# A change to a kernel

A Trainium2 kernel in raw Bass. Each change is traced through the code before it is run; then its result is given, and at the end why.

## The inputs

From the reference program:

~~~python
kernel_name = 'mk_adaln_attn_ffn_d1_seqx_r8_e46ab3'
~~~

The reference program's inputs, by name, type and shape:

~~~text
x: float32 [32, 32, 512]
itok_B_0_15: int32 [32]
L0_cond_weights: float32 [16, 32, 32]
L0_attn_wq: float32 [512, 4096]
L0_attn_wk: float32 [512, 1024]
L0_attn_wv: float32 [512, 1024]
L0_attn_wo: float32 [4096, 512]
L0_cond2_weights: float32 [16, 32, 32]
L0_ffn_qweight: float32 [512, 512]
L0_ffn_weight_scale: float32 []
L0_ffn_bias: float32 [512]
~~~

## The kernel

This version passes the check below. Parts that the changes do not touch are left out, as marked.

~~~python
from contextlib import ExitStack
import numpy as np
import concourse.bass as bass
from concourse import mybir
F32 = mybir.dt.float32
F32R = mybir.dt.float32r
BF16 = mybir.dt.bfloat16
I32 = mybir.dt.int32
ALU = mybir.AluOpType
ACT = mybir.ActivationFunctionType
AX_X = mybir.AxisListType.X
P = 128
BATCH, T, HID = 32, 32, 512
HEADS, KV, HD = 32, 8, 128
CONDS = 16
REP = HEADS // KV
ROWS = BATCH * T
TILES = ROWS // P
BPT = P // T
KC = HID // P
HALF = ROWS // 2
TPU = TILES // 2
BPU = HALF // T
ITEMS = 1 + REP
SCALE = 1.0 / float(np.sqrt(HD))
MASKED = -1.0e30
FP8_MAX = 448.0
EXP_BITS = 0x7F800000
HALF_BIT = 0x00400000
SHIFT = float(2 ** 20)
LEAST = 1.5 * 2.0 ** 14
C_COS, C_SIN, C_SVAL, C_CSEL, C_BLOCK, C_IDENT, C_TRI, C_ONE = 0, 32, 64, 68, 100, 104, 232, 360
C_WIDTH = C_ONE + P
V_LATE = 4
BY_POOL = (1, 3)
BIAS_ROWS = 33
ITEM_BANK = [0, 1, 2, 0, 1]
def constant_table():
# ... lines 39 to 47 left out
    emb = np.concatenate([freqs, freqs], axis=-1)
    sign = np.where(np.arange(HD) < HD // 2, -1.0, 1.0).astype(np.float32)
    part = np.arange(P)
    table = np.zeros((P, C_WIDTH), np.float32)
# ... lines 52 to 60 left out
def build(nc, x, itok, cond_w, wq, wk, wv, wo, cond2_w, qweight, w_scale, bias, consts, out):
    with ExitStack() as ctx:
        def sb(name, shape, dt=F32):
            return ctx.enter_context(nc.sbuf_tensor(name, shape, dt))
        def sem(name):
            return ctx.enter_context(nc.semaphore(name))
# ... lines 67 to 71 left out
        hT_hi = sb("hT_hi", [P, KC, ROWS], F32R)
        hT_lo = sb("hT_lo", [P, KC, ROWS], F32R)
        v_all = sb("v_all", [P, TILES, KV * HD])
        wq_hi = sb("wq_hi", [P, KC, REP * HD], F32R)
        wq_lo = sb("wq_lo", [P, KC, REP * HD], F32R)
        wk_hi = sb("wk_hi", [P, KC, HD], F32R)
        wk_lo = sb("wk_lo", [P, KC, HD], F32R)
        wo_hi = sb("wo_hi", [P, REP, HID], F32R)
        wo_lo = sb("wo_lo", [P, REP, HID], F32R)
        raw_q = sb("raw_q", [P, KC, REP * HD])
        raw_k = sb("raw_k", [P, KC, HD])
        raw_o = sb("raw_o", [P, REP, HID])
        o_hi = sb("o_hi", [P, TPU, REP * P], F32R)
        o_lo = sb("o_lo", [P, TPU, REP * P], F32R)
        q_rot = sb("q_rot", [P, REP, HALF])
        k_rot = sb("k_rot", [P, HALF])
        q_cos = [sb(f"q_cos{i}", [P, HALF]) for i in range(2)]
        q_swap = [sb(f"q_swap{i}", [P, HALF]) for i in range(2)]
        s_nat = sb("s_nat", [P, TPU * REP, T])
        s_exp = sb("s_exp", [P, TPU * REP, T])
        p_tr = sb("p_tr", [P, TPU * REP, T])
        s_max = sb("s_max", [P, TPU * REP])
        s_sum = sb("s_sum", [P, TPU * REP])
        s_rec = sb("s_rec", [P, TPU * REP])
        pb_hi = sb("pb_hi", [P, TPU * REP, BPT, T], F32R)
        pb_lo = sb("pb_lo", [P, TPU * REP, BPT, T], F32R)
        v_hi = sb("v_hi", [P, TPU, HD], F32R)
        v_lo = sb("v_lo", [P, TPU, HD], F32R)
        wbd2 = sb("wbd2", [P, TILES, BPT, T])
        tok_i = sb("tok_i", [P, BATCH], I32)
        tok_f = sb("tok_f", [P, BATCH])
        tok_eq = sb("tok_eq", [P, 4, BATCH])
        w8 = sb("w8", [P, KC, HID], BF16)
        wsc = sb("wsc", [P, 1])
        y_max = sb("y_max", [P, TILES])
        f_max = sb("f_max", [P, TILES])
        col = sb("col", [P, 12])
        row = sb("row", [1, 4])
        ones_r = sb("ones_r", [BIAS_ROWS, P], F32R)
        bank = [ctx.enter_context(nc.psum_tensor(f"bank{i}", [P, 512], F32)) for i in range(8)]
        q_ps = bank[0:3]
        s_ps = bank[3]
        o_ps = bank[4:6]
        w_ps = bank[6:8]
        sel_ps = [s_ps, o_ps[0]]
        dma_const, dma_x, dma_cond, dma_wv, dma_ffn = (sem(n) for n in ("dma_const", "dma_x0", "dma_cond", "dma_wv", "dma_ffn"))
        dma_x = [dma_x] + [sem(f"dma_x{i}") for i in range(1, TILES // 2)]
        dma_qk, dma_o, dma_out = sem("dma_qk"), sem("dma_o"), sem("dma_out")
        const_done, ones_zeroed, warm_done = sem("const_done"), sem("ones_zeroed"), sem("warm_done")
        tok_step, wc_step, sel_lhs, sel_lhs_pool = sem("tok_step"), sem("wc_step"), sem("sel_lhs"), sem("sel_lhs_pool")
        sel_mm, wbd_done = sem("sel_mm"), sem("wbd_done")
        h_mm, h_hi_done, h_lo_done = sem("h_mm"), sem("h_hi_done"), sem("h_lo_done")
        wv_hi_done, wv_lo_done, v_mm, v_copied = sem("wv_hi_done"), sem("wv_lo_done"), sem("v_mm"), sem("v_copied")
        w8_scaled, w8_step, wT_mm, wT_done = sem("w8_scaled"), sem("w8_step"), sem("wT_mm"), sem("wT_done")
        qk_hi_done, qk_lo_done, wo_hi_done, wo_lo_done = (sem(n) for n in ("qk_hi_done", "qk_lo_done", "wo_hi_done", "wo_lo_done"))
        proj_mm, swap_done, rope_mul, rope_done = sem("proj_mm"), sem("swap_done"), sem("rope_mul"), sem("rope_done")
        scores_mm, soft_step, exp_done = sem("scores_mm"), sem("soft_step"), sem("exp_done")
        p_hi_done, p_lo_done, v_hi_done, v_lo_done = (sem(n) for n in ("p_hi_done", "p_lo_done", "v_hi_done", "v_lo_done"))
        pv_mm, o_hi_done, o_lo_done, wo_mm, acc_done = (sem(n) for n in ("pv_mm", "o_hi_done", "o_lo_done", "wo_mm", "acc_done"))
        y_mm, y_copied, y_amax, tail_mm, tail_vec = (sem(n) for n in ("y_mm", "y_copied", "y_amax", "tail_mm", "tail_vec"))
        y_div_done, y_exp_done, y8_magic, y8_sum, y8_done = (
            sem(n) for n in ("y_div_done", "y_exp_done", "y8_magic", "y8_sum", "y8_done"))
        bias_step, bias_done, bias_hi_done = (sem(n) for n in ("bias_step", "bias_done", "bias_hi_done"))
        f_mm, f_amax, f_kept, f_step, f_div_done, f_clip, f_back, result, result_pool = (
            sem(n) for n in ("f_mm", "f_amax", "f_kept", "f_step", "f_div_done", "f_clip", "f_back", "result", "result_pool"))
        x_rows = x.rearrange("(j b) c h -> j (b c) h", b=BPT)
        out_rows = out.rearrange("(j b) c h -> j (b c) h", b=BPT)
        wq_v = wq.rearrange("(c p) n -> p c n", p=P)
        wk_v = wk.rearrange("(c p) n -> p c n", p=P)
# ... lines 141 to 166 left out
        f_div = lambda t: v_all[:, t, HID:2 * HID]
        f_keep = v_all[:, 0, 0:HID]
        by_t = lambda a: a.rearrange("p (b t) -> p b t", t=T)
        y_t = lambda t: (raw_q if t < TPU else raw_o)[:, t % TPU, :]
        y_sum = [flat(p_tr), flat(s_nat)]
        tmp_scaled = [s_nat[:].rearrange("p a t -> p (a t)"), s_exp[:].rearrange("p a t -> p (a t)")]
        tmp_sum = p_tr[:].rearrange("p a t -> p (a t)")
        def select_pair(eng, i):
            eq_b = tok_eq[:, :, 2 * i * BPT:2 * (i + 1) * BPT].unsqueeze(3).broadcast_to([P, 4, 2 * BPT, T])
            return eng.tensor_tensor(selector[i], eq_b, csel_b, ALU.mult)
        block = ctx.enter_context(nc.Block())
        @block.sync
        def _(sp):
            sp.dma_start(tok_i[:], itok.unsqueeze(0).broadcast_to([P, BATCH])).then_inc(dma_cond, 16)
            sp.dma_start(wcond[:, :, 0:T], cond_v).then_inc(dma_cond, 16)
            sp.dma_start(wcond[:, :, T:2 * T], cond2_v).then_inc(dma_cond, 16)
            sp.dma_start(cst[:], consts).then_inc(dma_const, 16)
            sp.dma_start(wsc[:], w_scale.broadcast_to([P, 1])).then_inc(dma_cond, 16)
            for t in range(0, TILES, 2):
                sp.dma_start(xacc[:, t:t + 2, :], x_rows[t:t + 2].rearrange("t p h -> p t h")).then_inc(dma_x[t // 2], 16)
                if t == 0:
                    sp.dma_start(raw_o[:], wv_v[:, :, 0:512]).then_inc(dma_wv, 16)
            sp.wait_ge(dma_wv, 16)
            sp.dma_start(raw_q[:], wv_v[:, :, 512:1024]).then_inc(dma_wv, 16)
            sp.dma_start(raw_k[:], wk_v[:, :, 0:HD]).then_inc(dma_qk, 16)
            sp.dma_start(q_rot[:], qw_v).then_inc(dma_ffn, 16)
            def load_weights(g):
                if isinstance(g, int) and g == 0:
                    sp.wait_ge(wv_lo_done, 2 * KC)
                else:
                    sp.wait_ge(qk_lo_done, g * ITEMS)
                    sp.dma_start(raw_k[:], wk_v[:, :, bass.ds(g * HD, HD)]).then_inc(dma_qk, 16)
                sp.dma_start(raw_q[:], wq_v[:, :, bass.ds(g * REP * HD, REP * HD)]).then_inc(dma_qk, 16)
                if not (isinstance(g, int) and g == 0):
                    sp.wait_ge(wo_lo_done, g * REP)
                sp.dma_start(raw_o[:], wo_v[:, bass.ds(g * REP, REP), :]).then_inc(dma_o, 16)
            load_weights(0)
            with sp.Fori(1, KV) as g:
                load_weights(g)
            sp.wait_ge(qk_lo_done, KV * ITEMS)
            sp.dma_start(bias_row, bias.unsqueeze(0).broadcast_to([BIAS_ROWS, HID])).then_inc(dma_ffn, 16)
            for t in range(TILES):
                if t in BY_POOL:
                    sp.wait_ge(result_pool, BY_POOL.index(t) + 1)
                else:
                    sp.wait_ge(result, t + 1 - sum(p < t for p in BY_POOL))
                sp.dma_start(out_rows[t], xacc[:, t, :]).then_inc(dma_out, 16)
            sp.wait_ge(dma_out, 16 * TILES)
        @block.gpsimd
        def _(pool):
            pool.memset(pb_hi[:].bitcast(F32), 0.0)
            pool.memset(pb_lo[:].bitcast(F32), 0.0).then_inc(const_done, 1)
            def qk_lo(g):
                for k in range(ITEMS):
                    pool.wait_ge(qk_hi_done, g * ITEMS + k + 1)
                    raw, hi, lo = ((raw_k[:], wk_hi[:], wk_lo[:]) if k == 0 else
                                   (w[:, :, (k - 1) * HD:k * HD] for w in (raw_q, wq_hi, wq_lo)))
                    pool.tensor_tensor(lo, raw, hi.bitcast(F32), ALU.subtract).then_inc(qk_lo_done, 1)
            def wo_lo_split(g, heads):
                for h in heads:
                    pool.wait_ge(wo_hi_done, g * REP + h + 1)
                    pool.tensor_tensor(wo_lo[:, h, :], raw_o[:, h, :], wo_hi[:, h, :].bitcast(F32),
                                       ALU.subtract).then_inc(wo_lo_done, 1)
            def v_low(g, r):
                u = 2 * g + r
                pool.wait_ge(v_hi_done, u + 1)
                pool.tensor_tensor(v_lo[:], v_all[:, r * TPU:(r + 1) * TPU, bass.ds(g * HD, HD)],
                                   v_hi[:].bitcast(F32), ALU.subtract).then_inc(v_lo_done, 1)
            def rope_add(g, r, k):
                n = 2 * ITEMS * g + ITEMS * r + k
                b = (ITEMS * r + k) % 2
                pool.wait_ge(rope_mul, n + 1)
                if not (isinstance(g, int) and 2 * g + r == 0):
                    pool.wait_ge(scores_mm, 2 * g + r)
                else:
                    pool.wait_ge(w8_step, 3 * KC)
                dst = k_rot[:] if k == 0 else q_rot[:, k - 1, :]
                pool.tensor_tensor(dst, q_cos[b][:], q_swap[b][:], ALU.add).then_inc(rope_done, 1)
            pool.wait_ge(tok_step, 2)
            for i in (1, 3):
                select_pair(pool, i).then_inc(sel_lhs_pool, 1)
            for c in range(2 * KC):
                raw, hi, lo = ((raw_o, wo_hi, wo_lo) if c < KC else (raw_q, o_hi, o_lo))
                pool.wait_ge(wv_hi_done, c + 1)
                pool.tensor_tensor(lo[:, c % KC, :], raw[:, c % KC, :], hi[:, c % KC, :].bitcast(F32),
                                   ALU.subtract).then_inc(wv_lo_done, 1)
            qk_lo(0)
            wo_lo_split(0, range(REP))
            def stage(cur, split_wo=None, split_qk=None):
                if split_wo is not None:
                    wo_lo_split(split_wo, range(0, 2))
                rope_add(*cur, 0)
                if split_wo is not None:
                    wo_lo_split(split_wo, range(2, 4))
                for k in range(1, ITEMS):
                    rope_add(*cur, k)
                if split_qk is not None:
                    qk_lo(split_qk)
                v_low(*cur)
            stage((0, 0))
            stage((0, 1), split_qk=1)
            with pool.Fori(1, KV - 1) as g:
                stage((g, 0))
                stage((g, 1), split_wo=g, split_qk=g + 1)
            stage((KV - 1, 0))
            stage((KV - 1, 1), split_wo=KV - 1)
            for i, t in enumerate(BY_POOL):
                pool.wait_ge(f_back, i + 1)
                pool.tensor_tensor(xacc[:, t, :], f_div(t), xacc[:, t, :], ALU.add).then_inc(result_pool, 1)
        @block.scalar
        def _(act):
            act.wait_ge(dma_cond, 64)
            act.activation(wc_part[0], wcond, ACT.Copy).then_inc(wc_step, 1)
            for i in (1, 2):
                act.wait_ge(wc_step, 2 * i)
                act.activation(wc_part[i], wc_rest, ACT.Copy).then_inc(wc_step, 1)
            act.wait_ge(dma_const, 16)
            act.activation(ident_bf[:], ident, ACT.Copy).then_inc(const_done, 1)
            act.activation(tri_bf[:], cst[:, C_TRI:C_TRI + P], ACT.Copy).then_inc(const_done, 1)
            act.activation(pos_bf[:], cst[:, C_IDENT:C_IDENT + T].unsqueeze(1).broadcast_to([P, TPU * REP, T]),
                           ACT.Copy).then_inc(const_done, 1)
            def h_high(t):
                act.wait_ge(h_mm, t + 1)
                act.activation(hT_hi[:, :, t * P:(t + 1) * P], q_ps[t % 3][:].rearrange("p (c r) -> p c r", c=KC),
                               ACT.Copy).then_inc(h_hi_done, 1)
            def wv_high(c):
                raw, hi = (raw_o, wo_hi) if c < KC else (raw_q, o_hi)
                act.wait_ge(dma_wv, 16 if c < KC else 32)
                act.activation(hi[:, c % KC, :], raw[:, c % KC, :], ACT.Copy).then_inc(wv_hi_done, 1)
            for c in range(KC):
                wv_high(c)
# ... lines 298 to 301 left out
            for c in range(KC):
                act.wait_ge(dma_ffn, 16)
                if c >= 2:
                    act.wait_ge(w8_step, 3 * (c - 1))
                act.activation(tmp_scaled[c % 2], q_rot[:, c, :], ACT.Copy, scale=SHIFT).then_inc(w8_scaled, 1)
            def qk_high(g, items):
                act.wait_ge(dma_qk, 32 * (g + 1))
                for k in items:
                    if not (isinstance(g, int) and g == 0):
                        act.wait_ge(proj_mm, 2 * ITEMS * g - ITEMS + k + 1)
                    raw, hi = ((raw_k[:], wk_hi[:]) if k == 0 else
                               (w[:, :, (k - 1) * HD:k * HD] for w in (raw_q, wq_hi)))
                    act.activation(hi, raw, ACT.Copy).then_inc(qk_hi_done, 1)
            def wo_high(g, heads):
                act.wait_ge(dma_o, 16 * (g + 1))
                if isinstance(g, int) and g == 0:
                    act.wait_ge(v_mm, TILES)
                else:
                    act.wait_ge(wo_mm, 2 * TPU * g)
                for h in heads:
                    act.activation(wo_hi[:, h, :], raw_o[:, h, :], ACT.Copy).then_inc(wo_hi_done, 1)
            def swap(g, r, k):
                n = 2 * ITEMS * g + ITEMS * r + k
                b = (ITEMS * r + k) % 2
                act.wait_ge(proj_mm, n + 1)
                if not (isinstance(g, int) and 2 * g + r == 0 and k < 2):
                    act.wait_ge(rope_done, n - 1)
                ps = q_ps[ITEM_BANK[k]]
                act.activation(q_swap[b][0:P // 2, :], ps[P // 2:P, :], ACT.Copy)
                act.activation(q_swap[b][P // 2:P, :], ps[0:P // 2, :], ACT.Copy).then_inc(swap_done, 1)
            def v_high(g, r):
                u = 2 * g + r
                if not (isinstance(g, int) and u == 0):
                    act.wait_ge(pv_mm, TPU * u)
                else:
                    act.wait_ge(v_copied, 2 * TILES)
                act.activation(v_hi[:], v_all[:, r * TPU:(r + 1) * TPU, bass.ds(g * HD, HD)],
                               ACT.Copy).then_inc(v_hi_done, 1)
            def exponent(g, r):
                u = 2 * g + r
                act.wait_ge(soft_step, 7 * u + 3)
                act.activation(s_exp[:], s_nat[:], ACT.Exp, scale=SCALE).then_inc(exp_done, 1)
            def p_high(g, r):
                u = 2 * g + r
                act.wait_ge(soft_step, 7 * u + 7)
                if isinstance(g, int) and u == 0:
                    act.wait_ge(const_done, 4)
                else:
                    act.wait_ge(pv_mm, TPU * u)
                for b in range(BPT):
                    s = slice(T * b, T * b + T)
                    act.activation(pb_hi[s, :, b, :], p_tr[s, :, :], ACT.Copy).then_inc(p_hi_done, 1)
            def o_high(g, r, j):
                u = 2 * g + r
                act.wait_ge(pv_mm, TPU * u + j + 1)
                if not (isinstance(g, int) and u == 0):
                    act.wait_ge(wo_mm, TPU * u - TPU + j + 1)
                elif j == 0:
                    act.wait_ge(v_mm, 2 * TILES)
                act.activation(o_hi[:, j, :], o_ps[j % 2][:], ACT.Copy).then_inc(o_hi_done, 1)
            qk_high(0, range(ITEMS))
            wo_high(0, range(REP))
            def stage(cur, last, split_wo=None, split_qk=None, early_scores=False):
                if split_wo is not None:
                    wo_high(split_wo, range(0, 2))
                swap(*cur, 0)
                if split_wo is not None:
                    wo_high(split_wo, range(2, 4))
                swap(*cur, 1)
                swap(*cur, 2)
                if last is not None:
                    o_high(*last, 0)
                swap(*cur, 3)
                if last is not None:
                    o_high(*last, 1)
                swap(*cur, 4)
                if split_qk is not None:
                    qk_high(split_qk, range(0, 2))
                if last is not None:
                    o_high(*last, 2)
                if split_qk is not None:
                    qk_high(split_qk, range(2, 4))
                if last is not None and not early_scores:
                    o_high(*last, 3)
                if split_qk is not None:
                    qk_high(split_qk, range(4, 5))
                if last is not None:
                    v_high(*cur)
                exponent(*cur)
                if early_scores:
                    o_high(*last, 3)
                p_high(*cur)
                if last is None:
                    v_high(*cur)
            stage((0, 0), None)
            stage((0, 1), (0, 0), split_qk=1)
            with act.Fori(1, KV - 1) as g:
                stage((g, 0), (g - 1, 1))
                stage((g, 1), (g, 0), split_wo=g, split_qk=g + 1)
            stage((KV - 1, 0), (KV - 2, 1))
            stage((KV - 1, 1), (KV - 1, 0), split_wo=KV - 1, early_scores=True)
            def y_copy(t):
                act.wait_ge(y_mm, t + 1)
                if t == 0:
                    act.wait_ge(qk_lo_done, KV * ITEMS)
                    act.wait_ge(wo_lo_done, KV * REP)
                if t >= TILES - 2:
                    act.wait_ge(y_amax, t + 1)
                act.activation(y_t(t), q_ps[t % 3][:], ACT.Copy).then_inc(y_copied, 1)
            last = (KV - 1, 1)
            for t in range(TPU - 1):
# ... lines 413 to 421 left out
            for h in range(2):
                act.wait_ge(wT_mm, h + 1)
                src = o_ps[h][:].bitcast(BF16).rearrange("p (a c o) -> p a c o", a=2, c=KC)
                for i in range(2):
                    dst = wT[i][:, :, 2 * h * P:2 * (h + 1) * P].rearrange("p c (a o) -> p a c o", a=2)
                    act.activation(dst, src[:, :, 2 * i:2 * (i + 1), :], ACT.Copy).then_inc(wT_done, 1)
            y_copy(TPU + 3)
            for t in range(TILES):
                if t == 0:
                    act.wait_ge(tail_vec, 4)
                act.activation(y_div(t), y_t(t), ACT.Copy, scale=col[:, 1:2]).then_inc(y_div_done, 1)
                if t == 1:
                    act.wait_ge(tail_vec, 5)
                if t > 0:
                    act.activation(y_exp(t), y_t(t), ACT.Copy, scale=col[:, 2:3]).then_inc(y_exp_done, 1)
                if t == 1:
                    act.wait_ge(bias_done, 1)
                    act.activation(bias_parts, bias_sc, ACT.Copy).then_inc(bias_hi_done, 1)
            act.wait_ge(f_amax, 1)
            act.activation(f_keep, bank[0][:], ACT.Copy).then_inc(f_kept, 1)
            act.wait_ge(tail_vec, 9)
            def f_divide(t):
                act.activation(f_div(t), f_keep if t == 0 else bank[t][:], ACT.Copy,
                               scale=col[:, 9:10]).then_inc(f_div_done, 1)
            for t in range(TILES):
                f_divide(t)
                b = {BY_POOL[0] + 2: BY_POOL[0], BY_POOL[1] + 1: BY_POOL[1]}.get(t)
                if b is not None:
                    act.wait_ge(f_clip, b + 1)
                    act.activation(f_div(b), f_div(b), ACT.Copy, scale=col[:, 7:8]).then_inc(f_back, 1)
        @block.tensor
        def _(pe):
            def raise_clock(count):
                for _ in range(count):
                    pe.matmul(bank[7][:], warm[:, 0:P], warm, start=True, stop=True)
            pe.wait_ge(warm_done, 1)
            raise_clock(14)
            for t in range(TILES):
                pe.wait_ge(sel_lhs_pool if t // 2 % 2 else sel_lhs, t // 4 + 1)
                for i in range(3):
                    if t == 0:
# ... lines 463 to 467 left out
                if t % TPU == TPU - 1:
                    mm.then_inc(sel_mm, 1)
            for t in range(TILES):
                pe.wait_ge(wbd_done, 1 if t < TPU else 3)
                pe.wait_ge(dma_x[t // 2], 16)
                if t >= 3:
                    pe.wait_ge(h_lo_done, t - 2)
                for c in range(KC):
                    mm = pe.matmul(q_ps[t % 3][:, c * P:(c + 1) * P], xacc[:, t, c * P:(c + 1) * P],
                                   wbd1[t // TPU][:, t % TPU, :, :], start=True, stop=True)
                mm.then_inc(h_mm, 1)
            def three_pass(dst, pairs, first_wait=None):
                n = len(pairs)
                for i, ((l_hi, l_lo), (r_hi, r_lo)) in enumerate(pairs):
                    pe.matmul(dst, l_hi, r_hi, start=(i == 0), stop=False)
                    pe.matmul(dst, l_hi, r_lo, start=False, stop=False)
                    mm = pe.matmul(dst, l_lo, r_hi, start=False, stop=(i == n - 1))
                return mm
            def values(i):
                n, t = divmod(i, TILES)
                hi, lo = (wo_hi, wo_lo) if n == 0 else (o_hi, o_lo)
                if t == 0:
                    pe.wait_ge(wv_lo_done, KC * (n + 1))
                pe.wait_ge(h_lo_done, t + 1)
                if i >= 2:
                    pe.wait_ge(v_copied, i - 1)
                rows = slice(t * P, (t + 1) * P)
                three_pass(w_ps[i % 2][:], [((hT_hi[:, c, rows], hT_lo[:, c, rows]), (hi[:, c, :], lo[:, c, :]))
                                            for c in range(KC)]).then_inc(v_mm, 1)
            for i in range(2 * TILES - V_LATE):
                values(i)
            def project(g, r, items):
                u = 2 * g + r
                zero = isinstance(g, int) and u == 0
                rows = slice(r * HALF, (r + 1) * HALF)
                for k in items:
                    n = 2 * ITEMS * g + ITEMS * r + k
                    if r == 0:
                        pe.wait_ge(qk_lo_done, g * ITEMS + k + 1)
                    if not zero:
                        pe.wait_ge(rope_mul, n - 2 if k in (0, 1) else (n - 4 if k == 2 else n - 2))
                    elif k >= 3:
                        pe.wait_ge(rope_mul, n - 2)
                    w = (wk_hi, wk_lo) if k == 0 else (wq_hi, wq_lo)
                    cols = slice(0, HD) if k == 0 else slice((k - 1) * HD, k * HD)
                    three_pass(q_ps[ITEM_BANK[k]][:],
                               [((w[0][:, c, cols], w[1][:, c, cols]), (hT_hi[:, c, rows], hT_lo[:, c, rows]))
                                for c in range(KC)]).then_inc(proj_mm, 1)
            def scores(g, r):
                u = 2 * g + r
                if not (isinstance(g, int) and u == 0):
                    pe.wait_ge(soft_step, 7 * u - 6)
                else:
                    pe.wait_ge(const_done, 4)
                pe.matmul(s_ps[:], tri_bf[:], pos_bf[:], start=True, stop=False, skip_group_check=True)
                pe.wait_ge(rope_done, ITEMS * (u + 1))
                for j in range(TPU):
                    for b in range(BPT):
                        cols = slice((j * BPT + b) * T, (j * BPT + b + 1) * T)
                        mm = pe.matmul(s_ps[T * b:T * (b + 1), j * P:(j + 1) * P], k_rot[:, cols], q_rot[:, :, cols],
                                       start=False, stop=True, skip_group_check=True)
                mm.then_inc(scores_mm, 1)
            def attend(g, r, j):
                u = 2 * g + r
                if j == 0:
                    pe.wait_ge(p_lo_done, BPT * (u + 1))
                    pe.wait_ge(v_lo_done, u + 1)
                if not (isinstance(g, int) and u == 0 and j < 2):
                    pe.wait_ge(o_lo_done, TPU * u + j - 1)
                heads = slice(j * REP, (j + 1) * REP)
                three_pass(o_ps[j % 2][:], [((v_hi[:, j, :], v_lo[:, j, :]),
                                             (pb_hi[:, heads, :, :], pb_lo[:, heads, :, :]))]).then_inc(pv_mm, 1)
            def project_out(g, r, j):
                u = 2 * g + r
                if j == 0:
                    pe.wait_ge(wo_lo_done, REP * (g + 1))
                pe.wait_ge(o_lo_done, TPU * u + j + 1)
                if not (isinstance(g, int) and u == 0 and j < 2):
                    pe.wait_ge(acc_done, TPU * u + j - 1)
                elif j == 0:
                    pe.wait_ge(v_copied, 2 * TILES)
                three_pass(w_ps[j % 2][:],
                           [((o_hi[:, j, h * P:(h + 1) * P], o_lo[:, j, h * P:(h + 1) * P]),
                             (wo_hi[:, h, :], wo_lo[:, h, :])) for h in range(REP)]).then_inc(wo_mm, 1)
            def stage(cur, last, late_values=((), ()), early_scores=False):
                project(*cur, range(ITEMS - 1 if last else ITEMS))
                for i in late_values[0]:
                    values(i)
                if last is not None:
                    attend(*last, 0)
                    attend(*last, 1)
                    project(*cur, range(ITEMS - 1, ITEMS))
                    for j in range(2):
                        project_out(*last, j)
                        attend(*last, j + 2)
                        if early_scores and j == 0:
                            scores(*cur)
                if not early_scores:
                    scores(*cur)
                if last is not None:
                    project_out(*last, 2)
                    project_out(*last, 3)
                for i in late_values[1]:
                    values(i)
# ... lines 572 to 577 left out
            stage((KV - 1, 0), (KV - 2, 1))
            stage((KV - 1, 1), (KV - 1, 0), early_scores=True)
            def mix2(t):
                pe.wait_ge(acc_done, TPU * 2 * (KV - 1) + t + 1)
                if t == 0:
                    pe.wait_ge(rope_mul, 2 * ITEMS * KV)
                if t >= 3:
                    pe.wait_ge(y_copied, t - 2)
                for c in range(KC):
                    mm = pe.matmul(q_ps[t % 3][:, c * P:(c + 1) * P], xacc[:, t, c * P:(c + 1) * P],
                                   wbd2[:, t, :, :], start=True, stop=True)
                mm.then_inc(y_mm, 1)
            last = (KV - 1, 1)
            for t in range(TPU - 1):
# ... lines 592 to 607 left out
            for c in range(KC):
# ... lines 609 to 612 left out
                if c % 2:
                    mm.then_inc(wT_mm, 1)
            def spread_max(n):
                ps = s_ps if n == 0 else q_ps[0]
                pe.wait_ge(tail_vec, 5 * n + 1)
                if n == 1:
                    pe.wait_ge(f_kept, 1)
                pe.transpose(ps[0:1, 0:P], col[:, 4 * n:4 * n + 1], ident).then_inc(tail_mm, 1)
                pe.wait_ge(tail_vec, 5 * n + 2)
                pe.matmul(ps[:, P:P + 1], cst[0:1, C_ONE:C_ONE + P], row[0:1, n:n + 1],
                          start=True, stop=True).then_inc(tail_mm, 1)
            spread_max(0)
            for t in range(TILES):
                if t == 0:
# ... lines 627 to 630 left out
                    pe.wait_ge(bias_done, 2)
                    pe.matmul(bank[t][:], ones_r[:], bias_parts, start=False, stop=True).then_inc(f_mm, 1)
                else:
                    pe.matmul(bank[t][:], ones_r[:], bias_parts, start=True, stop=False)
                    pe.wait_ge(y8_done, t + 1)
                    for c in range(KC):
                        mm = pe.matmul(bank[t][:], y8[:, t, c * P:(c + 1) * P], wT[c // 2][:, c % 2, :], start=False,
                                       stop=(c == KC - 1))
                    mm.then_inc(f_mm, 1)
            spread_max(1)
        @block.vector
        def _(dve):
# ... lines 643 to 654 left out
            dve.wait_ge(wc_step, 1)
            dve.tensor_tensor(wc_rest, wcond, wc_part[0], ALU.subtract).then_inc(wc_step, 1)
            dve.wait_ge(tok_step, 2)
            select_pair(dve, 0).then_inc(sel_lhs, 1)
            dve.wait_ge(wc_step, 3)
            dve.tensor_tensor(wc_rest, wc_rest, wc_part[1], ALU.subtract).then_inc(wc_step, 1)
            select_pair(dve, 2).then_inc(sel_lhs, 1)
            for half in range(2):
                dve.wait_ge(sel_mm, half + 1)
                picked = sel_ps[half][:, 0:TPU * 64].rearrange("p (t w d) -> p t w d", w=2, d=T)
                for w, dst in enumerate((wbd1[half], wbd2[:, half * TPU:(half + 1) * TPU])):
                    dve.tensor_tensor(dst, picked[:, :, w, :].unsqueeze(2).broadcast_to([P, TPU, BPT, T]), block_b,
                                      ALU.mult).then_inc(wbd_done, 1)
            def h_low(t):
                dve.wait_ge(h_hi_done, t + 1)
                cols = slice(t * P, (t + 1) * P)
                dve.tensor_tensor(hT_lo[:, :, cols], q_ps[t % 3][:].rearrange("p (c r) -> p c r", c=KC),
                                  hT_hi[:, :, cols].bitcast(F32), ALU.subtract).then_inc(h_lo_done, 1)
            for t in range(TILES):
                h_low(t)
            def round_e4m3(dst, scaled, plain, total, done, n):
                dve.tensor_scalar(scaled.bitcast(I32), scaled.bitcast(I32), EXP_BITS, HALF_BIT,
                                  ALU.bitwise_and, ALU.bitwise_or).then_inc(done, 1)
                dve.wait_ge(done, 3 * n + 1)
                dve.scalar_tensor_tensor(out=total, in0=scaled, scalar=LEAST, in1=plain, op0=ALU.max,
                                         op1=ALU.add).then_inc(done, 1)
                dve.wait_ge(done, 3 * n + 2)
                dve.scalar_tensor_tensor(out=dst, in0=scaled, scalar=LEAST, in1=total, op0=ALU.max,
                                         op1=ALU.subtract).then_inc(done, 1)
            def v_copy(i):
                n, t = divmod(i, TILES)
                dve.wait_ge(v_mm, i + 1)
                dve.tensor_copy(v_all[:, t, n * 512:(n + 1) * 512], w_ps[i % 2][:]).then_inc(v_copied, 1)
            for i in range(2 * TILES - V_LATE):
                v_copy(i)
# ... lines 690 to 693 left out
            def rope(g, r, k):
                n = 2 * ITEMS * g + ITEMS * r + k
                b = (ITEMS * r + k) % 2
                dve.wait_ge(swap_done, n + 1)
                if not (isinstance(g, int) and 2 * g + r == 0 and k < 2):
                    dve.wait_ge(rope_done, n - 1)
                dve.tensor_tensor(by_t(q_swap[b][:]), by_t(q_swap[b][:]), sin_b, ALU.mult)
                dve.tensor_tensor(by_t(q_cos[b][:]), by_t(q_ps[ITEM_BANK[k]][:]), cos_b,
                                  ALU.mult).then_inc(rope_mul, 1)
            def soft(g, r, step):
# ... lines 704 to 711 left out
                    op = dve.tensor_reduce(s_max[:], s_nat[:], AX_X, ALU.max)
                elif step == 2:
                    op = dve.tensor_tensor(s_nat[:], s_nat[:], s_max[:].unsqueeze(2).broadcast_to([P, TPU * REP, T]),
                                           ALU.subtract)
                elif step == 3:
                    dve.wait_ge(exp_done, u + 1)
                    op = dve.tensor_reduce(s_sum[:], s_exp[:], AX_X, ALU.add)
                elif step == 4:
                    op = dve.reciprocal(s_rec[:], s_sum[:])
                elif step == 5:
                    op = dve.tensor_tensor(s_nat[:], s_exp[:], s_rec[:].unsqueeze(2).broadcast_to([P, TPU * REP, T]),
                                           ALU.mult)
                elif step == 6:
                    if not (isinstance(g, int) and u == 0):
                        dve.wait_ge(p_hi_done, BPT * u)
                    op = dve.transpose(p_tr[:].rearrange("p a t -> p (a t)"), s_nat[:].rearrange("p a t -> p (a t)"))
                op.then_inc(soft_step, 1)
            def p_low(g, r):
                u = 2 * g + r
                for b in range(BPT):
                    s = slice(T * b, T * b + T)
                    dve.wait_ge(p_hi_done, BPT * u + b + 1)
                    if b == 0 and not (isinstance(g, int) and u == 0):
                        dve.wait_ge(pv_mm, TPU * u)
                    dve.tensor_tensor(pb_lo[s, :, b, :], p_tr[s, :, :], pb_hi[s, :, b, :].bitcast(F32),
                                      ALU.subtract).then_inc(p_lo_done, 1)
            def o_low(g, r, j):
                u = 2 * g + r
                dve.wait_ge(o_hi_done, TPU * u + j + 1)
                dve.tensor_tensor(o_lo[:, j, :], o_ps[j % 2][:], o_hi[:, j, :].bitcast(F32),
                                  ALU.subtract).then_inc(o_lo_done, 1)
            def accumulate(g, r, j):
                u = 2 * g + r
                tile = r * TPU + j
                dve.wait_ge(wo_mm, TPU * u + j + 1)
                if not (isinstance(g, int) and g == 0):
                    dve.wait_ge(acc_done, TPU * u - TPU)
                dve.tensor_tensor(xacc[:, tile, :], xacc[:, tile, :], w_ps[j % 2][:], ALU.add).then_inc(acc_done, 1)
            def stage(cur, last, late_values=((), ()), early_scores=False):
                for k in range(3):
                    rope(*cur, k)
                if last is not None:
                    o_low(*last, 0)
                rope(*cur, 3)
                if last is not None:
                    o_low(*last, 1)
                rope(*cur, 4)
                for i in late_values[0]:
                    v_copy(i)
                if last is not None:
                    accumulate(*last, 0)
                    o_low(*last, 2)
                    if not early_scores:
                        accumulate(*last, 1)
                        o_low(*last, 3)
                for step in range(3):
                    soft(*cur, step)
                if last is not None:
                    accumulate(*last, 1 if early_scores else 2)
                soft(*cur, 3)
                if early_scores:
                    o_low(*last, 3)
                for step in range(4, 7):
                    soft(*cur, step)
                if early_scores:
                    accumulate(*last, 2)
                    p_low(*cur)
                    accumulate(*last, 3)
                    return
                if last is not None:
                    accumulate(*last, 3)
                for i in late_values[1]:
                    v_copy(i)
                p_low(*cur)
            late = range(2 * TILES - V_LATE, 2 * TILES)
            stage((0, 0), None, (late[:V_LATE // 2], late[V_LATE // 2:]))
# ... lines 788 to 793 left out
            def y_largest(t):
                late = t >= TILES - 2
                dve.wait_ge(y_mm if late else y_copied, t + 1)
                dve.tensor_reduce(y_max[:, t:t + 1], q_ps[t % 3][:] if late else y_t(t), AX_X, ALU.max,
                                  apply_absolute_value=True).then_inc(y_amax, 1)
            last = (KV - 1, 1)
            y_largest(0)
# ... lines 801 to 815 left out
            def spread_largest(n, per_tile, ready):
                ps = s_ps if n == 0 else q_ps[0]
                dve.wait_ge(ready, TILES)
                dve.tensor_reduce(col[:, 4 * n:4 * n + 1], per_tile[:], AX_X, ALU.max).then_inc(tail_vec, 1)
                dve.wait_ge(tail_mm, 2 * n + 1)
                dve.tensor_reduce(row[0:1, n:n + 1], ps[0:1, 0:P], AX_X, ALU.max).then_inc(tail_vec, 1)
                dve.wait_ge(tail_mm, 2 * n + 2)
                return ps[:, P:P + 1]
# ... lines 824 to 829 left out
            def magic(t):
                if t > 0:
                    dve.wait_ge(y_exp_done, t)
                else:
                    dve.wait_ge(bias_step, 1)
                dve.tensor_scalar(y_exp(t).bitcast(I32), y_exp(t).bitcast(I32), EXP_BITS, HALF_BIT,
                                  ALU.bitwise_and, ALU.bitwise_or).then_inc(y8_magic, 1)
            def f_largest(t):
                dve.wait_ge(f_mm, t + 1)
                dve.tensor_reduce(f_max[:, t:t + 1], bank[t][:], AX_X, ALU.max,
                                  apply_absolute_value=True).then_inc(f_amax, 1)
            dve.tensor_scalar(y_exp(0), y_t(0), col[:, 1:2], SHIFT, ALU.mult, ALU.mult).then_inc(bias_step, 1)
            dve.tensor_scalar(col[:, 8:9], col[:, 3:4], wsc[:, 0:1], None, ALU.mult).then_inc(bias_step, 1)
# ... lines 843 to 845 left out
            for t in range(TILES):
# ... lines 847 to 857 left out
                dve.scalar_tensor_tensor(out=y8[:, t, :], in0=y_exp(t), scalar=LEAST, in1=y_sum[t % 2], op0=ALU.max,
                                         op1=ALU.subtract).then_inc(y8_done, 1)
                if t == 0:
                    dve.tensor_scalar(col[:, 5:6], col[:, 8:9], 1.0 / FP8_MAX, None, ALU.mult).then_inc(bias_step, 1)
# ... lines 862 to 864 left out
                    dve.tensor_tensor(bias_parts[low], bias_sc[low], bias_parts[low].bitcast(F32),
                                      ALU.subtract).then_inc(bias_done, 1)
                if t >= 2:
                    f_largest(t - 2)
# ... lines 869 to 876 left out
            def clip(t):
                dve.wait_ge(f_div_done, t + 1)
                dve.tensor_scalar(f_div(t), f_div(t), FP8_MAX, -FP8_MAX, ALU.min, ALU.max).then_inc(f_clip, 1)
            def add_back(t):
                dve.wait_ge(f_clip, t + 1)
                dve.scalar_tensor_tensor(out=xacc[:, t, :], in0=f_div(t), scalar=col[:, 7:8], in1=xacc[:, t, :],
                                         op0=ALU.mult, op1=ALU.add).then_inc(result, 1)
# ... lines 884 to 897 left out
_INS = ["x", "itok_B_0_15", "L0_cond_weights", "L0_attn_wq", "L0_attn_wk", "L0_attn_wv", "L0_attn_wo",
        "L0_cond2_weights", "L0_ffn_qweight", "L0_ffn_weight_scale", "L0_ffn_bias"]
def kernel(**inputs):
# ... lines 901 to 910 left out
    for name, a in arrays.items():
        args.append(nc.dram_tensor(name, a.shape, mybir.dt.from_np(a.dtype), kind="ExternalInput").ap())
    out = nc.dram_tensor("out_0", (BATCH, T, HID), F32, kind="ExternalOutput").ap()
# ... lines 914 to 917 left out
~~~

## The check

Each version is built for the chip and then run in the instruction-level simulator with its race detector on. The run must end, and the outputs must be finite and agree with the reference within bounds. A version can fail by a data race, a semaphore race, a deadlock, NaN or inf, wrong values, a read of memory that it has not written, or a refusal by the build. The simulator fills memory that was never written with NaN and refuses most reads of bytes that still belong to an earlier tile.

## Change 1, to the kernel above

~~~diff
--- before.py
+++ after.py
@@ -93,10 +93,9 @@
         s_max = sb("s_max", [P, TPU * REP])
         s_sum = sb("s_sum", [P, TPU * REP])
         s_rec = sb("s_rec", [P, TPU * REP])
-        pb_hi = sb("pb_hi", [P, TPU * REP, BPT, T], F32R)
-        pb_lo = sb("pb_lo", [P, TPU * REP, BPT, T], F32R)
-        v_hi = sb("v_hi", [P, TPU, HD], F32R)
-        v_lo = sb("v_lo", [P, TPU, HD], F32R)
+        p_st = [sb(f"p_st{i}", [P, TPU * REP, 2, T], F32R) for i in range(2)]
+        v_st = [sb(f"v_st{i}", [P, TPU, HD], F32R) for i in range(2)]
+        v_lo = [sb(f"v_lo{i}", [P, TPU, HD], F32R) for i in range(2)]
         wbd2 = sb("wbd2", [P, TILES, BPT, T])
         tok_i = sb("tok_i", [P, BATCH], I32)
         tok_f = sb("tok_f", [P, BATCH])
@@ -214,8 +213,10 @@
             sp.wait_ge(dma_out, 16 * TILES)
         @block.gpsimd
         def _(pool):
-            pool.memset(pb_hi[:].bitcast(F32), 0.0)
-            pool.memset(pb_lo[:].bitcast(F32), 0.0).then_inc(const_done, 1)
+            pool.memset(p_st[0][:].bitcast(F32), 0.0)
+            pool.memset(v_lo[0][:].bitcast(F32), 0.0)
+            pool.memset(v_lo[1][:].bitcast(F32), 0.0)
+            pool.memset(p_st[1][:].bitcast(F32), 0.0).then_inc(const_done, 1)
             def qk_lo(g):
                 for k in range(ITEMS):
                     pool.wait_ge(qk_hi_done, g * ITEMS + k + 1)
@@ -229,9 +230,14 @@
                                        ALU.subtract).then_inc(wo_lo_done, 1)
             def v_low(g, r):
                 u = 2 * g + r
+                if isinstance(g, int) and u == 0:
+                    pool.wait_ge(const_done, 4)
                 pool.wait_ge(v_hi_done, u + 1)
-                pool.tensor_tensor(v_lo[:], v_all[:, r * TPU:(r + 1) * TPU, bass.ds(g * HD, HD)],
-                                   v_hi[:].bitcast(F32), ALU.subtract).then_inc(v_lo_done, 1)
+                for i in range(2):
+                    own = slice(64 * i, 64 * (i + 1))
+                    pool.tensor_tensor(v_lo[i][own], v_all[own, r * TPU:(r + 1) * TPU, bass.ds(g * HD, HD)],
+                                       v_st[i][own].bitcast(F32), ALU.subtract).then_inc(v_lo_done, 1)
+                pool.wait_ge(v_lo_done, 2 * (u + 1))
             def rope_add(g, r, k):
                 n = 2 * ITEMS * g + ITEMS * r + k
                 b = (ITEMS * r + k) % 2
@@ -262,6 +268,9 @@
                     rope_add(*cur, k)
                 if split_qk is not None:
                     qk_lo(split_qk)
+                    pool.wait_ge(qk_lo_done, (split_qk + 1) * ITEMS)
+                else:
+                    pool.wait_ge(rope_done, ITEMS * (2 * cur[0] + cur[1] + 1))
                 v_low(*cur)
             stage((0, 0))
             stage((0, 1), split_qk=1)
@@ -335,8 +344,12 @@
                     act.wait_ge(pv_mm, TPU * u)
                 else:
                     act.wait_ge(v_copied, 2 * TILES)
-                act.activation(v_hi[:], v_all[:, r * TPU:(r + 1) * TPU, bass.ds(g * HD, HD)],
-                               ACT.Copy).then_inc(v_hi_done, 1)
+                for i in range(2):
+                    for half in range(2):
+                        op = act.activation(v_st[i][64 * half:64 * (half + 1)],
+                                            v_all[64 * i:64 * (i + 1), r * TPU:(r + 1) * TPU, bass.ds(g * HD, HD)],
+                                            ACT.Copy)
+                op.then_inc(v_hi_done, 1)
             def exponent(g, r):
                 u = 2 * g + r
                 act.wait_ge(soft_step, 7 * u + 3)
@@ -350,7 +363,7 @@
                     act.wait_ge(pv_mm, TPU * u)
                 for b in range(BPT):
                     s = slice(T * b, T * b + T)
-                    act.activation(pb_hi[s, :, b, :], p_tr[s, :, :], ACT.Copy).then_inc(p_hi_done, 1)
+                    act.activation(p_st[b // 2][s, :, b % 2, :], p_tr[s, :, :], ACT.Copy).then_inc(p_hi_done, 1)
             def o_high(g, r, j):
                 u = 2 * g + r
                 act.wait_ge(pv_mm, TPU * u + j + 1)
@@ -531,12 +544,16 @@
                 u = 2 * g + r
                 if j == 0:
                     pe.wait_ge(p_lo_done, BPT * (u + 1))
-                    pe.wait_ge(v_lo_done, u + 1)
+                    pe.wait_ge(v_lo_done, 2 * (u + 1))
                 if not (isinstance(g, int) and u == 0 and j < 2):
                     pe.wait_ge(o_lo_done, TPU * u + j - 1)
                 heads = slice(j * REP, (j + 1) * REP)
-                three_pass(o_ps[j % 2][:], [((v_hi[:, j, :], v_lo[:, j, :]),
-                                             (pb_hi[:, heads, :, :], pb_lo[:, heads, :, :]))]).then_inc(pv_mm, 1)
+                dst = o_ps[j % 2][:].rearrange("p (h b t) -> p h b t", h=REP, b=BPT)
+                for i in range(2):
+                    pair = dst[:, :, 2 * i:2 * (i + 1), :]
+                    pe.matmul(pair, v_st[i][:, j, :], p_st[i][:, heads, :, :], start=True, stop=False)
+                    mm = pe.matmul(pair, v_lo[i][:, j, :], p_st[i][:, heads, :, :], start=False, stop=True)
+                mm.then_inc(pv_mm, 1)
             def project_out(g, r, j):
                 u = 2 * g + r
                 if j == 0:
@@ -733,8 +750,9 @@
                     dve.wait_ge(p_hi_done, BPT * u + b + 1)
                     if b == 0 and not (isinstance(g, int) and u == 0):
                         dve.wait_ge(pv_mm, TPU * u)
-                    dve.tensor_tensor(pb_lo[s, :, b, :], p_tr[s, :, :], pb_hi[s, :, b, :].bitcast(F32),
-                                      ALU.subtract).then_inc(p_lo_done, 1)
+                    other = (b + 2) % 4
+                    dve.tensor_tensor(p_st[b // 2][T * other:T * other + T, :, b % 2, :], p_tr[s, :, :],
+                                      p_st[b // 2][s, :, b % 2, :].bitcast(F32), ALU.subtract).then_inc(p_lo_done, 1)
             def o_low(g, r, j):
                 u = 2 * g + r
                 dve.wait_ge(o_hi_done, TPU * u + j + 1)
~~~

### Trace

1. The hunks, in order.
   - Allocation: `pb_hi`, `pb_lo`, `v_hi` and `v_lo` go; lists `p_st`, `v_st` and `v_lo` of two tensors each come in.
   - Pool start: four memsets (`p_st[0]`, `v_lo[0]`, `v_lo[1]`, `p_st[1]`), the last incrementing `const_done`.
   - `v_low`: a wait on `const_done` at u = 0, two 64-partition subtracts each incrementing `v_lo_done`, and a wait for 2*(u+1).
   - Pool `stage`: a wait on `qk_lo_done` or `rope_done` before `v_low`.
   - `v_high`: four ACT copies, the last incrementing `v_hi_done`.
   - `p_high`: destination `p_st[b // 2][s, :, b % 2, :]`.
   - `attend`: `v_lo_done` threshold doubled; two pairs of matmuls into column subsets of `o_ps[j % 2]`.
   - `p_low`: the low part goes to partitions T*other of the same tensor.

2. Shapes and space. ROWS = 1024, TILES = 8, TPU = 4, REP = 4, BPT = 4. Old: two of 16*4*32*4 = 8192 bytes and two of 2048, 20480 in all. New: two of 4096 plus four of 2048, 16384. Usage shrinks, so space is no issue.

3. Is the stacked arithmetic right? For b = 0, `other` = 2: hi at partitions 0-31 and lo at 64-95 of `p_st[0]`, column block 0. For b = 1, `other` = 3: hi 32-63, lo 96-127, block 1. For b = 2, `other` = 0: `p_st[1]` hi 64-95, lo 0-31, block 0. For b = 3, `other` = 1: hi 96-127, lo 32-63, block 1. `v_st[i]` carries rows 64i..64i+63 of v in both halves. For b = 0 the lo rows 64-95 meet `v_st[0][64:96]`, which is v rows 0-31. For b = 2 the lo rows 0-31 meet `v_st[1][0:32]`, v rows 64-95. Both match, as do b = 1 and 3.
   The first matmul therefore gives v_hi*(p_hi + p_lo). The second uses `v_lo[i]`, nonzero only on `own` = 64i..64i+63, the partitions of the hi parts, and gives v_lo*p_hi. These are the three products of `three_pass`.

4. Is anything read unwritten? In `p_st[0]` block 0, partitions 32-63 and 96-127 are never written by ACT or DVE; the memset covers them and no later instruction dirties them. The same holds for the other blocks. The non-own half of each `v_lo[i]` is memset to zero. `v_st[i]` is filled by halves 0 and 1 for both i. No byte is left out.

5. Does one increment cover four memsets? The increment sits on the fourth. The Trainium skill states that each Q7 core starts instruction N+1 only after finishing its own share of N, and that completion is the join of all eight cores. All memsets span 128 partitions, so completion of the fourth on every core implies the first three. `const_done` still totals 1 + 3 ACT copies = 4, matching `act.wait_ge(const_done, 4)` and the PE wait.

6. Are the later writes ordered after the memsets? `p_high` at u = 0 waits for `const_done` 4; `p_low` waits `p_hi_done` b+1, after that. `v_low` at u = 0 waits for `const_done` 4 itself before overwriting `v_lo`. The three ACT increments come early in the ACT stream and depend on nothing that this Pool point supplies, so the wait is met. `v_high` writes `v_st`, which has no memset.

7. Do the `v_lo_done` counts agree? u = 0: increments to 2, PE waits 2. u = 7: 16 and 16. u = 15: 32 and 32. The two subtracts run on disjoint cores and could finish in either order, but every waiter wants both. The closing Pool wait stops unit u+1 from raising the count while one of unit u is outstanding.

8. Can the new Pool waits hang? `stage((0, 0))`: five rope adds, wait for ITEMS*1 = 5. `stage((0, 1), split_qk=1)`: `qk_lo(0)` gave 5, `qk_lo(1)` gives 10; the wait is (1+1)*5 = 10. Loop trip g = 3: r = 0 waits `rope_done` 5*7 = 35, units 0-6 giving 35; r = 1 waits `qk_lo_done` 5*5 = 25, with `qk_lo(4)` bringing 25. Stage (7, 1): `rope_done` 5*16 = 80, all issued. Every count comes from Pool instructions already issued, whose own waits stand earlier in the stream. No cycle is added.

9. Reuse across units: may ACT overwrite `v_st` or `p_st` while PE reads? `v_high` and `p_high` wait `pv_mm` TPU*u, and `mm.then_inc(pv_mm, 1)` is on the last of the four matmuls of each j. The Trainium skill states that matmuls start and complete in program order, so the count covers all four. Pool overwrites `v_lo` only after `v_hi_done` u+1, which follows the same `pv_mm`. The previous unit's reads of `p_st` by `p_low` precede those matmuls through `p_lo_done`. `v_low`'s reads of `v_st` precede them through `v_lo_done`.

10. Within one unit, do ACT and DVE collide in `p_st`? ACT writes hi only in partitions 0-63 of `p_st[0]` and 64-127 of `p_st[1]`; DVE writes lo only in the opposite halves. DVE reads block b after `p_hi_done` BPT*u + b + 1. The four `v_high` copies write disjoint halves with one increment on the last; the Trainium skill calls the ScalarE queue strict FIFO, and the pipeline finishes them in that order.

11. Does the second `start=True` damage the first pair? In bank `o_ps[j % 2]`, i = 0 writes b 0 and 1 of each head, columns h*128 + 0..63. Its second matmul closes that group. i = 1 then clears the written bits of the whole bank, but the Trainium skill says the data stay and only a later accumulate would notice. None follows on the first columns. i = 1 then overwrites columns h*128 + 64..127 and accumulates on them. All 512 columns are filled, and `o_low` and `o_high` read after `pv_mm`. `o_lo_done` still guards bank reuse.

12. Are the operands legal? The output pair is [128, 4, 2, 32], 256 fp32 in one bank; the moving operand is [128, 4, 2, 32]. Partition steps are one row. In `p_low` both SBUF inputs start at T*b, one quadrant, so the skill's hang condition for inputs in two quadrants does not arise; only the output moves, by 64 partitions. In `v_low` both inputs start at 64i. ACT's shift by 64 partitions has the form of `swap`. F32R tensors are written by converting engine ops or zero memsets.

13. Left-out lines: `soft` and `constant_table` in part; the printed softmax steps leave `p_tr` as `p_low` and `p_high` use it, with `p_hi_done` BPT*u still guarding its rewrite by the transpose.

14. Weighing. No fault was met. The riskiest new access is the Pool write of `v_lo[i][own]` over bytes that a Pool memset wrote, closed by `pool.wait_ge(const_done, 4)`; next is the second `start=True` in a shared bank, harmless because the first group is complete. The forecast is a pass.

Verdict before the run: it passes the check (chance of passing: 88 in 100).

### Result

The version passed the check.

## Why change 1 passed

A near version failed with a data race:

~~~text
RaceCondition: Serialization hazard (Pool instruction with Q7 core 4 reading SBUF partitions 64-79 then Pool instruction with Q7 core 0 reading SBUF partitions 64-79): the earlier instruction is Pool instruction #45 and engine Pool is only synchronized with Pool instructions through #38 when the current instruction issues; two Q7 cores both reading, or both writing, the same 16 SBUF partitions at the same time can corrupt data and hang the Pool engine (seen on trn2 hardware). Make the Pool engine wait for the earlier instruction's completion before it issues the current one.
Earlier instruction:
[cut]
~~~

From that version to this one:

~~~diff
--- before.py
+++ after.py
@@ -269,4 +269,7 @@
                 if split_qk is not None:
                     qk_lo(split_qk)
+                    pool.wait_ge(qk_lo_done, (split_qk + 1) * ITEMS)
+                else:
+                    pool.wait_ge(rope_done, ITEMS * (2 * cur[0] + cur[1] + 1))
                 v_low(*cur)
             stage((0, 0))
~~~

The riskiest place is the new `v_low`. Its second subtract works on `own` = 64 to 127 only. By the settled rule, a Pool compute instruction counts its cores from the operand's start partition, so core 0 reads partitions 64-79 there. In a full 128-partition Pool instruction, such as a `rope_add` or a `qk_lo` subtract, core 4 reads those partitions. Consecutive Pool instructions do not hold the cores together, so both cores could be on the same 16 partitions at once.

Two kinds of line keep them apart. On the way in, `pool.wait_ge(qk_lo_done, (split_qk + 1) * ITEMS)` or `pool.wait_ge(rope_done, ITEMS * (2 * cur[0] + cur[1] + 1))` makes Pool wait for its last full-width instructions. On the way out, `pool.wait_ge(v_lo_done, 2 * (u + 1))` does the same before the next full-width one.

The near version lacks only the entry waits. Its message names core 4 and then core 0, both reading partitions 64-79, with Pool synchronized only through #38 and the earlier instruction being #45. The earlier instruction is likely the last full-width subtract or add before `v_low`; its text is cut. The rule comes from the message.

On a chip. No chip run of this version is shown, and a pass in the simulator leaves that open.

The trace in hindsight. The forecast was right, but the trace missed the real risk. Step 8 asked of the new Pool waits only whether they hang, and never what they protect. Step 14 misplaced the danger: "The riskiest new access is the Pool write of `v_lo[i][own]`", closed by `const_done`; the riskiest access is the read of partitions 64-79 by core 0, closed by the entry waits on `qk_lo_done` and `rope_done`. Step 7 is incomplete: its closing wait also keeps the next full-width Pool instruction off the shifted cores. Its sentence "The two subtracts run on disjoint cores and could finish in either order" is false: with cores counted from the start partition, both 64-partition subtracts run on cores 0 to 3, one after the other; the counts hold all the same, because every waiter wants both. The counts recompute: 5, 10, 25, 35 and 80 in step 8; 2, 16 and 32 in step 7. The pass settles, for the checker, the doubts on the four-copy increment and the second `start=True`. Step 13 names left-out lines, on which the verdict did not rest.

To carry over. When a Pool instruction is cut to start at a partition other than 0, recount its cores from that start. Check that Pool waits for completion between it and the neighbouring full-width Pool instructions on both sides.
